# A change to a kernel

A Trainium2 kernel in raw Bass for eight cores. Each change is traced through the code before it is run; then its result is given, and at the end why.

## The inputs

From the reference program:

~~~python
kernel_name = 'mk_seq_postln_d1_jaxref_2048_3afae4'
def setup_inputs(seed: int = 0):
    np.random.seed(seed)
    _w = jnp.asarray
    def _L0_attn_setup():
        import jax, jax.numpy as jnp
        import numpy as np
        DIM = 2048
        N_HEADS = 32
        N_KV_HEADS = 8
        HEAD_DIM = 64
        REPEATS = N_HEADS // N_KV_HEADS
        SLIDING_WINDOW = 1024
        EPS = 1e-06
        B, T = (2, 2048)
        def _alibi_slopes(n):
            r = 2.0 ** (-8.0 / n)
            return jnp.asarray([r ** i for i in range(n)], dtype=jnp.float32)
        def _rms_norm(x, w, eps):
            var = jnp.mean(x * x, axis=-1, keepdims=True)
            return x * jax.lax.rsqrt(var + eps) * w
        key = jax.random.key(seed)
        ks = jax.random.split(key, 6)
        s = 0.02
        return {'x': jax.random.normal(ks[0], (B, T, DIM), jnp.float32), 'wq': jax.random.normal(ks[1], (N_HEADS * HEAD_DIM, DIM), jnp.float32) * s, 'wk': jax.random.normal(ks[2], (N_KV_HEADS * HEAD_DIM, DIM), jnp.float32) * s, 'wv': jax.random.normal(ks[3], (N_KV_HEADS * HEAD_DIM, DIM), jnp.float32) * s, 'wo': jax.random.normal(ks[4], (DIM, N_HEADS * HEAD_DIM), jnp.float32) * s, 'q_norm_w': jnp.ones((N_HEADS * HEAD_DIM,), jnp.float32), 'k_norm_w': jnp.ones((N_KV_HEADS * HEAD_DIM,), jnp.float32)}
    _L0_attn_in = _L0_attn_setup()
    def _L0_ffn_setup():
        import jax, jax.numpy as jnp
        import numpy as np
        NUM_EXPERTS = 8
        TOP_K = 2
        ROUTED_SCALE = 1.0
        D_MODEL = 2048
        D_FFN = 1408
        key = jax.random.key(seed)
        ks = jax.random.split(key, 8)
        s = 0.02
        return {'hidden_states': jax.random.normal(ks[0], (2, 1024, D_MODEL), jnp.float32), 'gate_w': jax.random.normal(ks[1], (NUM_EXPERTS, D_MODEL), jnp.float32) * s, 'w_gate': jax.random.normal(ks[2], (NUM_EXPERTS, D_MODEL, D_FFN), jnp.float32) * s, 'w_up': jax.random.normal(ks[3], (NUM_EXPERTS, D_MODEL, D_FFN), jnp.float32) * s, 'w_down': jax.random.normal(ks[4], (NUM_EXPERTS, D_FFN, D_MODEL), jnp.float32) * s, 'sw_gate': jax.random.normal(ks[5], (D_MODEL, D_FFN), jnp.float32) * s, 'sw_up': jax.random.normal(ks[6], (D_MODEL, D_FFN), jnp.float32) * s, 'sw_down': jax.random.normal(ks[7], (D_FFN, D_MODEL), jnp.float32) * s}
    _L0_ffn_in = _L0_ffn_setup()
    _d = {
        "L0_attn_x": _L0_attn_in["x"],
        "L0_attn_wq": _L0_attn_in["wq"],
        "L0_attn_wk": _L0_attn_in["wk"],
        "L0_attn_wv": _L0_attn_in["wv"],
        "L0_attn_wo": _L0_attn_in["wo"],
        "L0_attn_q_norm_w": _L0_attn_in["q_norm_w"],
        "L0_attn_k_norm_w": _L0_attn_in["k_norm_w"],
        "L0_ffn_gate_w": _L0_ffn_in["gate_w"],
        "L0_ffn_w_gate": _L0_ffn_in["w_gate"],
        "L0_ffn_w_up": _L0_ffn_in["w_up"],
        "L0_ffn_w_down": _L0_ffn_in["w_down"],
        "L0_ffn_sw_gate": _L0_ffn_in["sw_gate"],
        "L0_ffn_sw_up": _L0_ffn_in["sw_up"],
        "L0_ffn_sw_down": _L0_ffn_in["sw_down"],
    }
    _x0 = _d["L0_attn_x"]
    _d["L0_attn_x"] = jax.random.normal(jax.random.fold_in(jax.random.key(seed), 1), (1, 8192, 2048), dtype=_x0.dtype)
    del _x0
    return _d
~~~

## The kernel

This version passes the check below. Parts that the changes do not touch are left out, as marked.

~~~python
import numpy as np
from contextlib import ExitStack
import concourse.bacc as bacc
import concourse.bass as bass
import concourse.mybir as mybir
from concourse.bass import IndirectOffsetOnAxis as IOA
from concourse.bass_utils import run_bass_kernel_spmd
F32 = mybir.dt.float32
BF16 = mybir.dt.bfloat16
I32 = mybir.dt.int32
AF = mybir.ActivationFunctionType
ALU = mybir.AluOpType
AX = mybir.AxisListType
NCORE = 8
TC = 1024
TEXT = 2048
D = 2048
NH = 32
NKV = 8
DH = 64
WIN = 1024
DFF = 1408
NE = 8
NT = TC // 128
NS = TEXT // 128
ND = D // 128
NF = DFF // 128
SLOPES = [float(2.0 ** (-0.25 * h)) for h in range(NH)]
ARENA_BYTES = 211968
NI = NE + 3
CAP = 512
NSLOT = NI * CAP
MAINS = list(range(NE))
SPILLS = list(range(NE, NI))
ORDER = [0, 1, 2, 8, 3, 4, 9, 5, 6, 10, 7]
NPRE0, NPRE1, NPRE2 = 8, 32, 36
PRE_GU = [(e, NF - 1) for e in range(NE)] + [(e, 5) for e in range(2, NE)]
NPRE = 4 * NE + len(PRE_GU)
RT_W = 304
RT_COLS = ((0, 64), (64, 128), (128, 136), (136, 160), (160, 184), (184, 298))
R_MKB, R_DL, R_POS, R_PKI, R_SPI, R_CNT = 21, 22, 37, 53, 73, 80
class Tick:
    def __init__(self, sem):
        self.sem = sem
        self.n = 0
    def up(self):
        self.n += 1
        return self.sem
def build_nc():
    nc = bacc.Bacc("TRN2", target_bir_lowering=False)
    st = ExitStack()
    def din(n, s):
        return nc.dram_tensor(n, s, F32, kind="ExternalInput").ap()
    def dtmp(n, s):
        return nc.dram_tensor(n, s, BF16, kind="Internal").ap()
    XT = din("xt", [NS, 128, D])
    XO = din("xo", [TC, D])
    WKT = din("wkt", [128, ND * 512])
    WVT = din("wvt", [128, ND * 512])
    WQT = din("wqt", [128, ND * D])
    WOT = din("wot", [128, ND * D])
    QNW = din("qnw", [128, D])
    KNW = din("knw", [128, 512])
    GWT = din("gwt", [128, ND * NE])
    WGU = din("wgu", [(NE + 1) * NF * 128, 32 * 128])
    WDN = din("wdn", [(NE + 1) * 4 * 128, NF * 512])
    WGU_H = WGU.rearrange("r (h c) -> (r h) c", h=2)
    WDN_Q = WDN.rearrange("r (h c) -> (r h) c", h=4)
    WGU_B = dtmp("wgu_b", [len(PRE_GU), 128, 32 * 128])
    WDN_B = dtmp("wdn_b", [NE, 4, 128, NF * 512])
    KX = din("kx", [6, TEXT])
    QX = din("qx", [NH, 6, TC])
    QXD = dtmp("qx_b", [NH, 6, TC])
    TCON = din("tcon", [NH, TC])
    SELK = din("selk", [NKV, NH])
    MASKS = din("masks", [128, 256])
    LTRI = din("ltri", [128, 128])
    RTAB = din("rtab", [128, RT_W])
    TOKV = nc.dram_tensor("tokv", [128, 32], I32, kind="ExternalInput").ap()
    TABI = nc.dram_tensor("tabi", [NSLOT, 2], I32, kind="ExternalInput").ap()
    TAB = nc.dram_tensor("slot_table", [NSLOT, 2], I32, kind="Internal").ap()
    Y1D = dtmp("y1d", [TC, D])
    PK = dtmp("pk", [2 * TC, D])
    IDF = din("identf", [128, 128])
    Y = nc.dram_tensor("y", [TC, D], F32, kind="ExternalOutput").ap()
    arena = st.enter_context(
        nc.sbuf_tensor("arena", [128, ARENA_BYTES], mybir.dt.uint8))
    abase = nc.lookup_mloc(arena).addr
    def sb(name, off, shape, dtype):
        return nc.alloc_sbuf_tensor_at(name, shape, dtype, offset=abase + off)
    def sem(name):
        return st.enter_context(nc.semaphore(name))
    RA, RB, RC, RD, RE = 10240, 79872, 113664, 146432, 179200
# ... lines 94 to 96 left out
    small = sb("small", 1792, [128, 72], F32)
    bns = sb("bns", 2112, [128, 24], F32)
    aggr = sb("aggr", 2240, [128, 2], F32)
# ... lines 100 to 103 left out
    gg12 = sb("gg12", 2752, [128, 16], F32)
# ... lines 105 to 117 left out
    KTA = sb("KTA", RA, [128, NKV * TEXT], BF16)
    VA = sb("VA", 43008, [128, NS * 4 * 192], BF16)
# ... lines 120 to 130 left out
    QTA = [sb(f"QTA{i}", 100352 + 2048 * i, [128, TC], BF16)
           for i in range(4)]
    F = [sb(f"F{i}", 108544 + 2048 * i, [128, TC], BF16) for i in range(4)]
    X = [sb(f"X{i}", 116736 + 4096 * i, [128, TC], F32) for i in range(2)]
    DEN = [sb(f"DEN{i}", 124928 + 4096 * i, [128, TC], F32)
# ... lines 136 to 138 left out
    WO_EARLY = 8
    woT = [sb(f"woT{i}", RE + 4096 * i if i < 8 else 67584 + 4096 * (i - 8),
              [128, D], BF16) for i in range(ND)]
    ACC = [sb(f"ACC{i}", 43008 + 8192 * i if i < 3 else
# ... lines 143 to 157 left out
    mkb = sb("mkb", 1280, [128, 64], BF16)
    LTb = sb("LTb", 768, [128, 128], BF16)
    assert off <= 9344
    ygT = [sb(f"ygT{i}", RA + 16384 * ((i + 1) % 2), [128, ND * CAP], BF16)
           for i in range(2)]
    hTs = [sb(f"hTs{i}", 67584 + 2048 * i, [128, TC], BF16)
           for i in range(NF)]
    hT = [sb(f"hT{i}", 67584 + 1024 * i, [128, CAP], BF16)
          for i in range(NF)]
    Ygt = [sb(f"Ygt{i}", 90112 + 4096 * i, [128, D], BF16) for i in range(2)]
    gs = [sb(f"gs{i}", 98304 + 1024 * i, [128, 512], BF16) for i in range(2)]
    gu = [sb(f"gu{i}", RD + 8192 * i, [128, 32 * 128], BF16)
          for i in range(4)]
    wd = [sb(f"wd{i}", RE + 11264 * i, [128, NF * 512], BF16)
          for i in range(2)]
    Dsb = [sb(f"Dsb{i}", (201728, 205824, 78848, 82944)[i], [128, D], BF16)
           for i in range(4)]
    rload = [sb(f"rload{i}", RD + 8192 * i, [128, 2 * D], BF16)
             for i in range(3)]
    pst = ExitStack()
    def psum(name, shape, dtype=F32):
        return pst.enter_context(nc.psum_tensor(name, shape, dtype))
# ... lines 180 to 189 left out
    for i in range(3):
        pst.enter_context(nc.psum_tensor(f"skip{i}", [128, TC], F32))
# ... lines 192 to 199 left out
    pd = [psum(f"pd{i}", [128, 512]) for i in range(3)]
# ... lines 201 to 269 left out
    s_gd = sem("y1_normed")
# ... lines 271 to 276 left out
    s_rd = sem("route_dve")
    s_gu = [sem(f"gate_up_ld{i}") for i in range(4)]
    s_wd = [sem(f"down_ld{i}") for i in range(2)]
    s_gt = [sem(f"gathered{i}") for i in range(2)]
    s_gtp = sem("g_transposed")
    s_gev = sem("g_evac")
    s_eg = sem("gate_proj")
    s_eu = sem("up_proj")
    s_es = sem("silu_set")
    s_eh = sem("h_set")
    s_ed = sem("down_proj")
    s_ee = sem("down_evac")
    s_sa = sem("shared_added")
    s_sc = [sem(f"pk_stored{i}") for i in range(4)]
    s_rl = [sem(f"pk_ld{i}") for i in range(3)]
    s_fd = sem("final_dve")
    s_fa = sem("final_act")
    s_fy = sem("y_ready")
    s_out = sem("y_stored")
    KTv = KTA[:].rearrange("p (k s) -> p k s", s=TEXT)
    VAv = VA[:].rearrange("p (j k c) -> p j k c", k=4, c=192)
    qnv = qn[:].rearrange("p (j t c) -> p j t c", t=NT, c=128)
    y1v = y1T[:].rearrange("p (a t) -> p a t", t=TC)
    NP = NI + 1
    def v_of(pos, fc):
        return 2 * fc if pos == 0 else 2 * NF + NF * (pos - 1) + fc
    def v_done(k):
        return 2 * (k + 1) if k < NF else k + 1 + NF
    def m_of(pos, q, a):
        return 8 * q + a if pos == 0 else 32 + 16 * (pos - 1) + 4 * q + a
    def m_done(d):
        return 8 * (d + 1) if d < 4 else 32 + 4 * (d - 3)
    def spilled(pos):
        return pos > 0 and ORDER[pos - 1] >= NE
    def gu_need(k):
        return sum(32 if spilled(i // NF) else 16
                   for i in range(k % 4, k + 1, 4))
    def wd_need(d):
        return sum(64 if spilled(i // 4) else 16
                   for i in range(d % 2, d + 1, 2))
    def col(pos):
        return 4 * ORDER[pos - 1]
    def transposes(e, pb, src, half):
        for i in range(7):
            dc = 8 * half + i
            e.transpose(pb[:, 128 * i:128 * (i + 1)],
                        src[:, 128 * dc:128 * (dc + 1)], idb[:])
        dc = 8 * half + 7
        return e.transpose(pb[:, 896:1024], src[:, 128 * dc:128 * (dc + 1)],
                           idb[:])
    def kv_of(s):
        return 2 * (s // 8) + s % 2
# ... lines 329 to 341 left out
    def squares(g):
        if g == 0:
            return [(7, 1)]
        if g == 1:
            return [(0, 0)]
        return [(g - 2, 1), (g - 1, 0)]
    def cast_parts(i):
        if i < 4 * NE:
            r = 128 * i
            return WDN_B[i // 4, i % 4], WDN[r:r + 128, :]
        ex, fc = PRE_GU[i - 4 * NE]
        r = 128 * (NF * ex + fc)
        return WGU_B[i - 4 * NE], WGU[r:r + 128, :]
    def pool_casts(e, first, last):
        for i in range(first, min(last, NPRE)):
            if i >= 4:
                e.wait_ge(s_wcx[i % 4], 16 * (i // 4))
            dst, src = cast_parts(i)
            e.dma_start(dst, src).then_inc(s_wcx[i % 4], 16)
    bound = {}
    def load_gu(e, pos, fc):
        k = NF * pos + fc
        b = k % 4
        if k >= 4:
            e.wait_ge(s_eu, v_done(k - 4))
        inst = ORDER[pos - 1] if pos else NE
        if pos and inst >= NE:
            c = 2 * ((inst - NE) * NF + fc)
            for h in range(2):
                e.indirect_dma_start(
                    gu[b][:, 2048 * h:2048 * (h + 1)], None, WGU_H,
                    IOA(spidx[:, c + h:c + h + 1], 0),
                    bounds_check=bound["gu"], oob_is_err=False
                ).then_inc(s_gu[b], 16)
        elif (inst, fc) in PRE_GU:
            i = PRE_GU.index((inst, fc))
            n = 4 * NE + i
            e.wait_ge(s_wcx[n % 4], 16 * (n // 4 + 1))
            e.dma_start(gu[b][:], WGU_B[i]).then_inc(s_gu[b], 16)
        else:
            r = 128 * (NF * inst + fc)
            e.dma_start(gu[b][:], WGU[r:r + 128, :]).then_inc(s_gu[b], 16)
    def load_down(e, pos, q):
        d = 4 * pos + q
        b = d % 2
        if d >= 2:
            e.wait_ge(s_ed, m_done(d - 2))
        inst = ORDER[pos - 1] if pos else NE
        if pos and inst >= NE:
            c = 6 * NF + 4 * ((inst - NE) * 4 + q)
            for h in range(4):
                e.indirect_dma_start(
                    wd[b][:, 1408 * h:1408 * (h + 1)], None, WDN_Q,
                    IOA(spidx[:, c + h:c + h + 1], 0),
                    bounds_check=bound["wd"], oob_is_err=False
                ).then_inc(s_wd[b], 16)
        elif pos:
            n = 4 * inst + q
            e.wait_ge(s_wcx[n % 4], 16 * (n // 4 + 1))
            e.dma_start(wd[b][:], WDN_B[inst, q]).then_inc(s_wd[b], 16)
        else:
            r = 128 * (4 * NE + q)
            e.dma_start(wd[b][:], WDN[r:r + 128, :]).then_inc(s_wd[b], 16)
    def gather(e, pos, a):
        g = 4 * (pos - 1) + a
        if g >= 2:
            e.wait_ge(s_gtp, 2 * (g - 1))
        c = col(pos) + a
        e.indirect_dma_start(
            Ygt[a % 2][:], None, Y1D, IOA(idxall[:, 2 * c:2 * c + 1], 0),
            bounds_check=bound["y1"], oob_is_err=False
        ).then_inc(s_gt[a % 2], 16)
    def scatter(e, pos, a):
        e.wait_ge(s_ee, m_of(pos, 3, a) - 31)
        c = col(pos) + a
        e.indirect_dma_start(
            PK, IOA(idxall[:, 2 * c + 1:2 * c + 2], 0), Dsb[a][:], None,
            bounds_check=bound["pk"], oob_is_err=False
        ).then_inc(s_sc[a], 16)
    def pool_program(e):
# ... lines 422 to 464 left out
        for fc in range(4):
# ... lines 466 to 478 left out
        for fc in range(4, NF):
# ... lines 480 to 482 left out
        e.wait_ge(s_tkl, 16)
        e.wait_ge(s_rd, R_SPI)
        gather(e, 1, 0)
        gather(e, 1, 1)
        for pos in range(NP):
            load_down(e, pos, 0)
            load_down(e, pos, 1)
            if pos + 1 < NP:
                load_gu(e, pos + 1, 0)
            if pos == 0:
                gather(e, 1, 2)
            load_down(e, pos, 2)
            if pos + 1 < NP:
                load_gu(e, pos + 1, 1)
            if pos == 0:
                gather(e, 1, 3)
            load_down(e, pos, 3)
            for fc in range(2, NF if pos + 1 < NP else 0):
                load_gu(e, pos + 1, fc)
                if fc in (2, 3, 7, 9) and pos + 2 < NP:
                    gather(e, pos + 2, (0, 0, 0, 1, 0, 0, 0, 2, 0, 3)[fc])
                if fc == 4 and pos >= 1:
                    for a in range(4):
                        scatter(e, pos, a)
        for a in range(4):
            scatter(e, NP - 1, a)
    def sync_program(e):
        e.dma_start(kwb[:], KNW).then_inc(s_kwl, 16)
        e.dma_start(idf[:], IDF).then_inc(s_idf, 16)
        e.dma_start(selk[:], SELK).then_inc(s_sel, 16)
        e.wait_ge(s_vmm, NT)
        e.dma_start(qwb[:], QNW).then_inc(s_qwl, 16)
        e.dma_start(tcon[:], TCON).then_inc(s_tcl, 16)
        e.dma_start(TAB, TABI).then_inc(s_tki, 16)
        e.wait_ge(s_mev, NT)
        e.wait_ge(s_qxc, 16)
        e.dma_start(QXD[:, 4, :], r_all).then_inc(s_qxw, 16)
        e.wait_ge(s_qxw, 16)
        for s in range(NH):
            if s >= 4:
                e.wait_ge(s_as, 9 * (s - 3))
            else:
                e.wait_ge(s_qmm, 4 * NT)
            e.dma_start(QTA[s % 4][64:70, :], QXD[s]
                        ).then_inc(s_qxl[s % 4], 16)
        e.wait_ge(s_qsc, 4 * NT)
        e.dma_start(rtab[:], RTAB).then_inc(s_rtl, 16)
        e.dma_start(tokv[:], TOKV).then_inc(s_rtl, 16)
        e.wait_ge(s_ao, ND)
        for t in range(NT):
            e.dma_start(ACC[t][:], XO[128 * t:128 * (t + 1), :]
                        ).then_inc(s_xl[t // 2], 16)
        for t in range(NT):
            e.wait_ge(s_ybf, t + 1)
            e.dma_start(Y1D[128 * t:128 * (t + 1), :], ybf[:]
                        ).then_inc(s_y1d, 16)
        e.wait_ge(s_tks, 256)
        e.dma_start(idxall[:].rearrange("p (a c) -> p a c", c=2),
                    TAB.rearrange("(a p) c -> p a c", p=128)
                    ).then_inc(s_tkl, 16)
        for a in range(4):
            e.wait_ge(s_sc[a], 16 * NI)
        e.wait_ge(s_eu, v_done(NF * NP - 1))
        for t in range(NT):
            if t >= 3:
                e.wait_ge(s_fd, 8 * (t - 3) + 2)
            e.dma_start(rload[t % 3][:],
                        PK[256 * t:256 * (t + 1), :]
                        .rearrange("(p j) d -> p (j d)", j=2)
                        ).then_inc(s_rl[t % 3], 16)
            if t >= 2:
                e.wait_ge(s_fy, t - 1)
                e.dma_start(Y[128 * (t - 2):128 * (t - 1), :], ACC[t - 2][:]
                            ).then_inc(s_out, 16)
        for t in range(NT - 2, NT):
            e.wait_ge(s_fy, t + 1)
            e.dma_start(Y[128 * t:128 * (t + 1), :], ACC[t][:]
                        ).then_inc(s_out, 16)
        e.wait_ge(s_out, 16 * NT)
    def pe_program(e):
        e.wait_ge(s_idb, 16)
        for j in range(NS + 1):
# ... lines 565 to 728 left out
        def shared_gate_up(fc):
            b = fc % 4
            e.wait_ge(s_gu[b], 16 * (fc // 4 + 1))
            for th in range(2):
                v = v_of(0, fc) + th
                if v >= 2:
                    e.wait_ge(s_es, v - 1)
                for a in range(ND):
                    i = e.matmul(pG[v % 2][:],
                                 gu[b][:, 128 * a:128 * (a + 1)],
                                 y1v[:, a, 512 * th:512 * (th + 1)],
                                 start=(a == 0), stop=(a == ND - 1))
                i.then_inc(s_eg, 1)
                if v >= 2:
                    e.wait_ge(s_eh, v - 1)
                for a in range(ND):
                    i = e.matmul(pU[v % 2][:],
                                 gu[b][:, 2048 + 128 * a:2176 + 128 * a],
                                 y1v[:, a, 512 * th:512 * (th + 1)],
                                 start=(a == 0), stop=(a == ND - 1))
                i.then_inc(s_eu, 1)
        def gathered_transposed(pos, h):
            a, half = h // 2, h % 2
            if half == 0:
                e.wait_ge(s_gt[a % 2], 16 * (2 * (pos - 1) + a // 2 + 1))
            n = 8 * (pos - 1) + h
            if n >= 1:
                e.wait_ge(s_gev, n)
            transposes(e, ptE, Ygt[a % 2], half).then_inc(s_gtp, 1)
        shared_gate_up(0)
        e.wait_ge(s_lt, 16)
        e.wait_ge(s_rd, R_MKB)
        e.matmul(pL[:, 64:128], LTb[:], mkb[:], start=True, stop=True)
        e.matmul(pL[:, 128:192], ones_b[:], mkb[:], start=True, stop=True
                 ).then_inc(s_rp, 1)
        for fc in range(1, NF):
            shared_gate_up(fc)
        e.wait_ge(s_eh, 2 * NF)
        e.wait_ge(s_rd, R_POS)
        for q in range(4):
            e.wait_ge(s_wd[q % 2], 16 * (q // 2 + 1))
            for t in range(NT):
                m = m_of(0, q, t)
                if m >= 3:
                    e.wait_ge(s_sa, m - 2)
                for fc in range(NF):
                    i = e.matmul(pd[m % 3][:],
                                 hTs[fc][:, 128 * t:128 * (t + 1)],
                                 wd[q % 2][:, 512 * fc:512 * (fc + 1)],
                                 start=(fc == 0), stop=(fc == NF - 1))
                i.then_inc(s_ed, 1)
                if t % 4 == 3:
                    gathered_transposed(1, m // 4)
        one = e.alloc_register("one")
        e.reg_mov(one, 1)
        sizes = [e.alloc_register(f"size{i}") for i in range(5)]
        shapes = [e.shape_register(i) for i in range(5)]
        for pos in range(1, NP):
# ... lines 787 to 791 left out
                e.move_shape([shapes[i]],
                             [[(one, sizes[i])] + [(one, one)] * 3])
            e.wait_ge(s_gev, 8 * pos)
            yT = ygT[pos % 2]
            for fc in range(NF):
                k = NF * pos + fc
                b = k % 4
# ... lines 799 to 810 left out
                for a in range(ND):
                    i = e.matmul(
# ... lines 813 to 816 left out
                        start=(a == 0), stop=(a == ND - 1))
                i.then_inc(s_eu, 1)
                if 2 <= fc < 10 and pos + 1 < NP:
                    gathered_transposed(pos + 1, fc - 2)
            e.wait_ge(s_eh, v_of(pos, NF - 1) + 1)
            for q in range(4):
                d = 4 * pos + q
                e.wait_ge(s_wd[d % 2], wd_need(d))
                for a in range(4):
                    m = m_of(pos, q, a)
                    if m < 35:
                        e.wait_ge(s_sa, m - 2)
                    else:
                        e.wait_ge(s_ee, m - 34)
                    for fc in range(NF):
                        i = e.matmul(
                            pd[m % 3][:].shape_from_register(shapes[1 + a]),
                            hT[fc][:, 128 * a:128 * (a + 1)],
                            wd[d % 2][:, 512 * fc:512 * (fc + 1)]
                            .shape_from_register(shapes[1 + a]),
                            start=(fc == 0), stop=(fc == NF - 1))
                    i.then_inc(s_ed, 1)
    def act_program(e):
        e.wait_ge(s_set, 1)
        for j in range(NS):
            e.wait_ge(s_kmm, j + 1)
# ... lines 843 to 906 left out
        def silu(v):
            e.wait_ge(s_eg, v + 1)
            if v >= 2:
                e.wait_ge(s_eh, v - 1)
            e.activation(gs[v % 2][:], pG[v % 2][:], AF.Silu
                         ).then_inc(s_es, 1)
        for v in range(2 * NF):
            silu(v)
        for pos in range(1, NP):
            for fc in range(NF):
                silu(v_of(pos, fc))
            for q in range(4):
                for a in range(4):
# ... lines 920 to 923 left out
                    e.activation(Dsb[a][:, 512 * q:512 * (q + 1)],
                                 pd[m % 3][:], AF.Copy).then_inc(s_ee, 1)
        for t in range(NT):
            e.wait_ge(s_fd, 8 * t + 7)
            e.activation(small[:, 24:25], aggr[:, 1:2], AF.Sqrt,
                         bias=epsc[:, 1:2]).then_inc(s_fa, 1)
    def route(e):
        r = rt
        n = [0]
        def done(i, name=None):
            n[0] += 1
            i.then_inc(s_rd, 1)
            assert name is None or name == n[0], n
        def own():
            e.wait_ge(s_rd, n[0])
        def te(ap):
            return ap.rearrange("p (t e) -> p t e", e=NE)
        def over_t(ap):
            return ap.unsqueeze(1).broadcast_to([128, NT, NE])
        def over_e(ap):
            return ap.unsqueeze(2).broadcast_to([128, NT, NE])
# ... lines 945 to 985 left out
        done(e.tensor_tensor(r["pos"][:], pL[:, 64:128], r["bs"][:, 0:64],
                             ALU.add), R_POS)
# ... lines 988 to 1030 left out
        def by_k(ap):
            return ap.rearrange("p (k e) -> p k e", e=NE)
        def over_k(ap):
            return ap.unsqueeze(1).broadcast_to([128, 3, NE])
# ... lines 1035 to 1081 left out
        done(e.tensor_scalar(cf[:, :, 1:5], cf[:, :, 1:5], 1.0, None,
                             ALU.add))
        own()
        done(e.tensor_copy(cnt[:], r["cf"][:, 0:5 * NI]), R_CNT)
    def dve_program(e):
        e.memset(ones_b[:], 1.0)
        e.memset(ones8[:], 1.0)
# ... lines 1089 to 1190 left out
        def queries(jt):
            e.wait_ge(s_ttp, jt + 1)
            for b in range(2):
                i = e.tensor_copy(QTA[(2 * jt + b) % 4][0:64, :],
                                  pTQ[64 * b:64 * (b + 1), :])
            i.then_inc(s_tev, 1)
# ... lines 1197 to 1263 left out
        def gathered_copied(pos, h):
            a, half = h // 2, h % 2
            e.wait_ge(s_gtp, 8 * (pos - 1) + h + 1)
            e.tensor_copy(
                ygT[pos % 2][:].rearrange("p (a s) -> p a s", s=CAP)
                [:, 8 * half:8 * half + 8, 128 * a:128 * (a + 1)],
                ptE[:].rearrange("p (a s) -> p a s", s=128)
            ).then_inc(s_gev, 1)
        for fc in range(NF):
            for th in range(2):
                v = v_of(0, fc) + th
                e.wait_ge(s_eu, v + 1)
                e.wait_ge(s_es, v + 1)
                e.tensor_tensor(hTs[fc][:, 512 * th:512 * (th + 1)],
                                gs[v % 2][:], pU[v % 2][:], ALU.mult
                                ).then_inc(s_eh, 1)
        for q in range(4):
            for t in range(NT):
                m = m_of(0, q, t)
                e.wait_ge(s_ed, m + 1)
                acc = ACC[t][:, 512 * q:512 * (q + 1)]
                e.tensor_tensor(acc, acc, pd[m % 3][:], ALU.add
                                ).then_inc(s_sa, 1)
                if t % 4 == 3:
                    gathered_copied(1, m // 4)
        for pos in range(1, NP):
            for fc in range(NF):
                v = v_of(pos, fc)
                e.wait_ge(s_eu, v + 1)
                e.wait_ge(s_es, v + 1)
                e.tensor_tensor(hT[fc][:], gs[v % 2][:], pU[v % 2][:],
                                ALU.mult).then_inc(s_eh, 1)
                if 2 <= fc < 10 and pos + 1 < NP:
                    gathered_copied(pos + 1, fc - 2)
        fd = Tick(s_fd)
        e.wait_ge(s_sa, 32)
        for t in range(NT):
            e.wait_ge(s_rl[t % 3], 16 * (t // 3 + 1))
            if t >= 1:
                e.wait_ge(s_fy, t)
            for j in range(2):
                if j == 1:
                    e.wait_ge(fd.sem, fd.n)
                e.scalar_tensor_tensor(
                    ACC[t][:], rload[t % 3][:, D * j:D * (j + 1)],
                    gg12[:, 2 * t + j:2 * t + j + 1], ACC[t][:],
                    ALU.mult, ALU.add).then_inc(fd.up(), 1)
            e.wait_ge(fd.sem, fd.n)
            for c in range(4):
                e.bn_stats(bns[:, 6 * c:6 * (c + 1)],
                           ACC[t][:, 512 * c:512 * (c + 1)]
                           ).then_inc(fd.up(), 1)
            e.wait_ge(fd.sem, fd.n)
            e.bn_aggr(aggr[:], bns[:]).then_inc(fd.up(), 1)
            e.wait_ge(s_fa, t + 1)
            e.reciprocal(small[:, 25:26], small[:, 24:25]
                         ).then_inc(fd.up(), 1)
            e.wait_ge(fd.sem, fd.n)
            e.tensor_scalar(ACC[t][:], ACC[t][:], aggr[:, 0:1],
                            small[:, 25:26], ALU.subtract, ALU.mult
                            ).then_inc(s_fy, 1)
    with nc.Block() as block:
        block.tensor(pe_program)
        block.scalar(act_program)
# ... lines 1328 to 1332 left out
def bf16_round(a):
    u = np.ascontiguousarray(a, dtype=np.float32).view(np.uint32)
    u = (u + 0x7FFF + ((u >> 16) & 1)) & 0xFFFF0000
    return u.astype(np.uint32).view(np.float32)
RT_W = 304
RT_COLS = ((0, 64), (64, 128), (128, 136), (136, 160), (160, 184), (184, 298))
R_MKB, R_DL, R_POS, R_PKI, R_SPI, R_CNT = 21, 22, 37, 53, 73, 80
def head_of(s):
    return 8 * (s // 8) + (s // 2) % 4 + 4 * (s % 2)
def host_consts(core):
    s = np.arange(TEXT)
    kx = np.zeros((6, TEXT), dtype=np.float32)
    kx[0:2] = 128.0 * (s // 128 - 8)
    kx[2:4] = s % 128
    kx[4] = 1.0
    if core == 0:
        kx[5, 0:TC] = -1e5
    slopes = np.array([SLOPES[head_of(i)] for i in range(NH)],
                      dtype=np.float32)
    hi = bf16_round(slopes)
    lo = bf16_round(slopes - hi)
    qx = np.zeros((NH, 6, TC), dtype=np.float32)
    qx[:, 0] = qx[:, 2] = hi[:, None]
    qx[:, 1] = qx[:, 3] = lo[:, None]
    qx[:, 5] = 1.0
    t = np.arange(TC, dtype=np.float32)
    tcon = np.ascontiguousarray(-slopes[:, None] * t[None, :])
    selk = np.zeros((NKV, NH), dtype=np.float32)
    for i in range(NH):
        selk[head_of(i) // 4, i] = -1.0
    ps = np.arange(128)[:, None]
    pt = np.arange(128)[None, :]
    masks = np.zeros((128, 256), dtype=np.float32)
    masks[:, 0:128] = np.where(ps > pt, -1e9, 0.0)
    masks[:, 128:256] = np.where(ps < pt, -1e9, 0.0)
    return dict(kx=kx, qx=qx, tcon=tcon, selk=selk, masks=masks,
                identf=np.eye(128, dtype=np.float32))
def host_moe_consts():
# ... lines 1371 to 1375 left out
    rtab[:, a:b] = np.tile(e8, NT)
    rtab[:, c:d] = np.tile(CAP * e8, NT)
# ... lines 1378 to 1380 left out
    rtab[:, f:g] = np.tile(e8, 3)
    a, b = RT_COLS[5]
    m, n = np.arange(2 * NF), np.arange(16)
    rtab[:, a:a + 6 * NF] = np.tile(256 * (m // 2) + m % 2, 3) + 2 * p
    rtab[:, a + 6 * NF:b] = np.tile(512 * (n // 4) + n % 4, 3) + 4 * p
# ... lines 1386 to 1392 left out
def _get_nc():
    if "nc" not in _nc_cache:
        _nc_cache["nc"] = build_nc()
    return _nc_cache["nc"]
def by_partition(w):
    n = w.shape[1]
    return np.ascontiguousarray(
        w.reshape(ND, 128, n).transpose(1, 0, 2).reshape(128, ND * n))
def gate_up_rows(wg, wu, sg, su):
    out = np.empty((NE + 1, NF, 128, 2, ND, 128), dtype=np.float32)
    for e in range(NE + 1):
        for i, w in enumerate((wg[e], wu[e]) if e < NE else (sg, su)):
            out[e, :, :, i] = (w.reshape(ND, 128, NF, 128)
                               .transpose(2, 1, 0, 3))
    return out.reshape((NE + 1) * NF * 128, 32 * 128)
def down_rows(wd, sd):
    out = np.empty((NE + 1, 4, 128, NF, 512), dtype=np.float32)
    for e in range(NE + 1):
        w = wd[e] if e < NE else sd
        out[e] = w.reshape(NF, 128, 4, 512).transpose(2, 1, 0, 3)
    return out.reshape((NE + 1) * 4 * 128, NF * 512)
# ... lines 1414 to 1452 left out
~~~

## The check

Each version is built for the chip and then run in the instruction-level simulator with its race detector on. The run must end, and the outputs must be finite and agree with the reference within bounds. A version can fail by a data race, a semaphore race, a deadlock, NaN or inf, wrong values, a read of memory that it has not written, or a refusal by the build. The simulator fills memory that was never written with NaN and refuses most reads of bytes that still belong to an earlier tile. The race detector takes semaphore waits and drains, with what follows from them, as order. Queue order serves between TensorE's matmuls and transposes, except in the row-tile case below; on another engine it does not order a compute instruction's write after an earlier compute instruction's read, whatever the distance. It also counts as data races, when nothing orders them, two engines on one PSUM bank and 32-partition quadrant, reads included; two matmuls from different row tiles of one tiling mode into one bank and quadrant; and two Pool instructions in which different Q7 cores both read or both write the same 16 partitions, the cores being counted from each operand's start partition. A wait on an engine's compute instruction covers its earlier compute instructions. Most reads of SBUF or PSUM bytes last written under another tensor's name are refused, padding included.

## Change 1, to the kernel above

~~~diff
--- before.py
+++ after.py
@@ -81,6 +81,7 @@
     TAB = nc.dram_tensor("slot_table", [NSLOT, 2], I32, kind="Internal").ap()
     Y1D = dtmp("y1d", [TC, D])
     PK = dtmp("pk", [2 * TC, D])
+    Y1F = nc.dram_tensor("y1_kept", [TC, D], F32, kind="Internal").ap()
     IDF = din("identf", [128, 128])
     Y = nc.dram_tensor("y", [TC, D], F32, kind="ExternalOutput").ap()
     arena = st.enter_context(
@@ -158,11 +159,11 @@
     mkb = sb("mkb", 1280, [128, 64], BF16)
     LTb = sb("LTb", 768, [128, 128], BF16)
     assert off <= 9344
-    ygT = [sb(f"ygT{i}", RA + 16384 * ((i + 1) % 2), [128, ND * CAP], BF16)
-           for i in range(2)]
+    ygT = [sb(f"ygT{i}", (10240, 26624, 43008)[i], [128, ND * CAP], BF16)
+           for i in range(3)]
     hTs = [sb(f"hTs{i}", 67584 + 2048 * i, [128, TC], BF16)
            for i in range(NF)]
-    hT = [sb(f"hT{i}", 67584 + 1024 * i, [128, CAP], BF16)
+    hT = [sb(f"hT{i}", 100352 + 1024 * i, [128, CAP], BF16)
           for i in range(NF)]
     Ygt = [sb(f"Ygt{i}", 90112 + 4096 * i, [128, D], BF16) for i in range(2)]
     gs = [sb(f"gs{i}", 98304 + 1024 * i, [128, 512], BF16) for i in range(2)]
@@ -170,10 +171,13 @@
           for i in range(4)]
     wd = [sb(f"wd{i}", RE + 11264 * i, [128, NF * 512], BF16)
           for i in range(2)]
-    Dsb = [sb(f"Dsb{i}", (201728, 205824, 78848, 82944)[i], [128, D], BF16)
+    sd = [sb(f"sd{i}", (111616, 122880, 134144, 43008)[i], [128, NF * 512],
+             BF16) for i in range(4)]
+    Dsb = [sb(f"Dsb{i}", (201728, 205824, 59392, 63488)[i], [128, D], BF16)
            for i in range(4)]
-    rload = [sb(f"rload{i}", RD + 8192 * i, [128, 2 * D], BF16)
-             for i in range(3)]
+    yk = [sb(f"yk{i}", RD + 8192 * i, [128, D], F32) for i in range(4)]
+    rload = [sb(f"rload{i}", 10240 + 8192 * i, [128, 2 * D], BF16)
+             for i in range(4)]
     pst = ExitStack()
     def psum(name, shape, dtype=F32):
         return pst.enter_context(nc.psum_tensor(name, shape, dtype))
@@ -277,6 +281,9 @@
     s_rd = sem("route_dve")
     s_gu = [sem(f"gate_up_ld{i}") for i in range(4)]
     s_wd = [sem(f"down_ld{i}") for i in range(2)]
+    s_sd = [sem(f"shared_down_ld{i}") for i in range(4)]
+    s_yk = [sem(f"y1_back{i}") for i in range(4)]
+    s_yp = sem("y1_parked")
     s_gt = [sem(f"gathered{i}") for i in range(2)]
     s_gtp = sem("g_transposed")
     s_gev = sem("g_evac")
@@ -288,31 +295,34 @@
     s_ee = sem("down_evac")
     s_sa = sem("shared_added")
     s_sc = [sem(f"pk_stored{i}") for i in range(4)]
-    s_rl = [sem(f"pk_ld{i}") for i in range(3)]
+    s_rl = [sem(f"pk_ld{i}") for i in range(4)]
     s_fd = sem("final_dve")
     s_fa = sem("final_act")
     s_fy = sem("y_ready")
-    s_out = sem("y_stored")
+    s_out = [sem(f"y_stored{i}") for i in range(4)]
     KTv = KTA[:].rearrange("p (k s) -> p k s", s=TEXT)
     VAv = VA[:].rearrange("p (j k c) -> p j k c", k=4, c=192)
     qnv = qn[:].rearrange("p (j t c) -> p j t c", t=NT, c=128)
     y1v = y1T[:].rearrange("p (a t) -> p a t", t=TC)
     NP = NI + 1
+    MR = 16 * NI
     def v_of(pos, fc):
         return 2 * fc if pos == 0 else 2 * NF + NF * (pos - 1) + fc
     def v_done(k):
         return 2 * (k + 1) if k < NF else k + 1 + NF
     def m_of(pos, q, a):
-        return 8 * q + a if pos == 0 else 32 + 16 * (pos - 1) + 4 * q + a
+        return 16 * (pos - 1) + 4 * q + a
     def m_done(d):
-        return 8 * (d + 1) if d < 4 else 32 + 4 * (d - 3)
+        return 4 * (d + 1)
+    def y_of(pos):
+        return 2 if pos == 1 else pos % 2
     def spilled(pos):
         return pos > 0 and ORDER[pos - 1] >= NE
     def gu_need(k):
         return sum(32 if spilled(i // NF) else 16
                    for i in range(k % 4, k + 1, 4))
     def wd_need(d):
-        return sum(64 if spilled(i // 4) else 16
+        return sum(64 if spilled(i // 4 + 1) else 16
                    for i in range(d % 2, d + 1, 2))
     def col(pos):
         return 4 * ORDER[pos - 1]
@@ -382,12 +392,12 @@
             r = 128 * (NF * inst + fc)
             e.dma_start(gu[b][:], WGU[r:r + 128, :]).then_inc(s_gu[b], 16)
     def load_down(e, pos, q):
-        d = 4 * pos + q
+        d = 4 * (pos - 1) + q
         b = d % 2
         if d >= 2:
             e.wait_ge(s_ed, m_done(d - 2))
-        inst = ORDER[pos - 1] if pos else NE
-        if pos and inst >= NE:
+        inst = ORDER[pos - 1]
+        if inst >= NE:
             c = 6 * NF + 4 * ((inst - NE) * 4 + q)
             for h in range(4):
                 e.indirect_dma_start(
@@ -395,13 +405,15 @@
                     IOA(spidx[:, c + h:c + h + 1], 0),
                     bounds_check=bound["wd"], oob_is_err=False
                 ).then_inc(s_wd[b], 16)
-        elif pos:
+        else:
             n = 4 * inst + q
             e.wait_ge(s_wcx[n % 4], 16 * (n // 4 + 1))
             e.dma_start(wd[b][:], WDN_B[inst, q]).then_inc(s_wd[b], 16)
-        else:
-            r = 128 * (4 * NE + q)
-            e.dma_start(wd[b][:], WDN[r:r + 128, :]).then_inc(s_wd[b], 16)
+    def load_shared_down(e, q):
+        if q == 3:
+            e.wait_ge(s_eu, v_of(2, 0))
+        r = 128 * (4 * NE + q)
+        e.dma_start(sd[q][:], WDN[r:r + 128, :]).then_inc(s_sd[q], 16)
     def gather(e, pos, a):
         g = 4 * (pos - 1) + a
         if g >= 2:
@@ -412,7 +424,7 @@
             bounds_check=bound["y1"], oob_is_err=False
         ).then_inc(s_gt[a % 2], 16)
     def scatter(e, pos, a):
-        e.wait_ge(s_ee, m_of(pos, 3, a) - 31)
+        e.wait_ge(s_ee, m_of(pos, 3, a) + 1)
         c = col(pos) + a
         e.indirect_dma_start(
             PK, IOA(idxall[:, 2 * c + 1:2 * c + 2], 0), Dsb[a][:], None,
@@ -484,19 +496,22 @@
         e.wait_ge(s_rd, R_SPI)
         gather(e, 1, 0)
         gather(e, 1, 1)
+        e.wait_ge(s_yp, 16 * NT)
         for pos in range(NP):
-            load_down(e, pos, 0)
-            load_down(e, pos, 1)
+            if pos >= 1:
+                load_down(e, pos, 0)
+                load_down(e, pos, 1)
             if pos + 1 < NP:
                 load_gu(e, pos + 1, 0)
-            if pos == 0:
-                gather(e, 1, 2)
-            load_down(e, pos, 2)
+            if pos >= 1:
+                load_down(e, pos, 2)
             if pos + 1 < NP:
                 load_gu(e, pos + 1, 1)
-            if pos == 0:
+            if pos >= 1:
+                load_down(e, pos, 3)
+            else:
+                gather(e, 1, 2)
                 gather(e, 1, 3)
-            load_down(e, pos, 3)
             for fc in range(2, NF if pos + 1 < NP else 0):
                 load_gu(e, pos + 1, fc)
                 if fc in (2, 3, 7, 9) and pos + 2 < NP:
@@ -504,6 +519,10 @@
                 if fc == 4 and pos >= 1:
                     for a in range(4):
                         scatter(e, pos, a)
+                if fc == 10 and spilled(pos + 1):
+                    load_shared_down(e, ORDER[pos] - NE)
+                if fc == 6 and pos + 1 == NP - 1:
+                    load_shared_down(e, 3)
         for a in range(4):
             scatter(e, NP - 1, a)
     def sync_program(e):
@@ -536,29 +555,48 @@
             e.wait_ge(s_ybf, t + 1)
             e.dma_start(Y1D[128 * t:128 * (t + 1), :], ybf[:]
                         ).then_inc(s_y1d, 16)
+            if t >= 1:
+                e.wait_ge(s_gd, t)
+                e.dma_start(Y1F[128 * (t - 1):128 * t, :], ACC[t - 1][:]
+                            ).then_inc(s_yp, 16)
+        e.wait_ge(s_gd, NT)
+        e.dma_start(Y1F[128 * (NT - 1):128 * NT, :], ACC[NT - 1][:]
+                    ).then_inc(s_yp, 16)
         e.wait_ge(s_tks, 256)
         e.dma_start(idxall[:].rearrange("p (a c) -> p a c", c=2),
                     TAB.rearrange("(a p) c -> p a c", p=128)
                     ).then_inc(s_tkl, 16)
+        e.wait_ge(s_eu, v_done(NF * NP - 1))
+        e.wait_ge(s_yp, 16 * NT)
+        for t in range(4):
+            e.dma_start(yk[t][:], Y1F[128 * t:128 * (t + 1), :]
+                        ).then_inc(s_yk[t], 16)
         for a in range(4):
             e.wait_ge(s_sc[a], 16 * NI)
-        e.wait_ge(s_eu, v_done(NF * NP - 1))
-        for t in range(NT):
+        for t in range(NT + 1):
+            if t < NT:
+                if t >= 4:
+                    e.wait_ge(s_fd, 8 * (t - 4) + 2)
+                e.dma_start(rload[t % 4][:],
+                            PK[256 * t:256 * (t + 1), :]
+                            .rearrange("(p j) d -> p (j d)", j=2)
+                            ).then_inc(s_rl[t % 4], 16)
             if t >= 3:
-                e.wait_ge(s_fd, 8 * (t - 3) + 2)
-            e.dma_start(rload[t % 3][:],
-                        PK[256 * t:256 * (t + 1), :]
-                        .rearrange("(p j) d -> p (j d)", j=2)
-                        ).then_inc(s_rl[t % 3], 16)
-            if t >= 2:
-                e.wait_ge(s_fy, t - 1)
-                e.dma_start(Y[128 * (t - 2):128 * (t - 1), :], ACC[t - 2][:]
-                            ).then_inc(s_out, 16)
-        for t in range(NT - 2, NT):
-            e.wait_ge(s_fy, t + 1)
-            e.dma_start(Y[128 * t:128 * (t + 1), :], ACC[t][:]
-                        ).then_inc(s_out, 16)
-        e.wait_ge(s_out, 16 * NT)
+                u = t - 3
+                e.wait_ge(s_fy, u + 1)
+                e.dma_start(Y[128 * u:128 * (u + 1), :], yk[u % 4][:]
+                            ).then_inc(s_out[u % 4], 16)
+                if u + 4 < NT:
+                    e.wait_ge(s_out[u % 4], 16)
+                    e.dma_start(yk[u % 4][:],
+                                Y1F[128 * (u + 4):128 * (u + 5), :]
+                                ).then_inc(s_yk[u % 4], 16)
+        for u in range(NT - 2, NT):
+            e.wait_ge(s_fy, u + 1)
+            e.dma_start(Y[128 * u:128 * (u + 1), :], yk[u % 4][:]
+                        ).then_inc(s_out[u % 4], 16)
+        for i in range(4):
+            e.wait_ge(s_out[i], 32)
     def pe_program(e):
         e.wait_ge(s_idb, 16)
         for j in range(NS + 1):
@@ -761,24 +799,12 @@
         e.matmul(pL[:, 64:128], LTb[:], mkb[:], start=True, stop=True)
         e.matmul(pL[:, 128:192], ones_b[:], mkb[:], start=True, stop=True
                  ).then_inc(s_rp, 1)
+        e.wait_ge(s_yp, 16 * NT)
         for fc in range(1, NF):
             shared_gate_up(fc)
-        e.wait_ge(s_eh, 2 * NF)
-        e.wait_ge(s_rd, R_POS)
-        for q in range(4):
-            e.wait_ge(s_wd[q % 2], 16 * (q // 2 + 1))
-            for t in range(NT):
-                m = m_of(0, q, t)
-                if m >= 3:
-                    e.wait_ge(s_sa, m - 2)
-                for fc in range(NF):
-                    i = e.matmul(pd[m % 3][:],
-                                 hTs[fc][:, 128 * t:128 * (t + 1)],
-                                 wd[q % 2][:, 512 * fc:512 * (fc + 1)],
-                                 start=(fc == 0), stop=(fc == NF - 1))
-                i.then_inc(s_ed, 1)
-                if t % 4 == 3:
-                    gathered_transposed(1, m // 4)
+            if fc in (8, 10):
+                for h in range(4):
+                    gathered_transposed(1, h + (4 if fc == 10 else 0))
         one = e.alloc_register("one")
         e.reg_mov(one, 1)
         sizes = [e.alloc_register(f"size{i}") for i in range(5)]
@@ -792,7 +818,7 @@
                 e.move_shape([shapes[i]],
                              [[(one, sizes[i])] + [(one, one)] * 3])
             e.wait_ge(s_gev, 8 * pos)
-            yT = ygT[pos % 2]
+            yT = ygT[y_of(pos)]
             for fc in range(NF):
                 k = NF * pos + fc
                 b = k % 4
@@ -820,14 +846,12 @@
                     gathered_transposed(pos + 1, fc - 2)
             e.wait_ge(s_eh, v_of(pos, NF - 1) + 1)
             for q in range(4):
-                d = 4 * pos + q
+                d = 4 * (pos - 1) + q
                 e.wait_ge(s_wd[d % 2], wd_need(d))
                 for a in range(4):
                     m = m_of(pos, q, a)
-                    if m < 35:
-                        e.wait_ge(s_sa, m - 2)
-                    else:
-                        e.wait_ge(s_ee, m - 34)
+                    if m >= 3:
+                        e.wait_ge(s_ee, m - 2)
                     for fc in range(NF):
                         i = e.matmul(
                             pd[m % 3][:].shape_from_register(shapes[1 + a]),
@@ -836,6 +860,21 @@
                             .shape_from_register(shapes[1 + a]),
                             start=(fc == 0), stop=(fc == NF - 1))
                     i.then_inc(s_ed, 1)
+        for t in range(NT):
+            for q in range(4):
+                if t == 0:
+                    e.wait_ge(s_sd[q], 16)
+                m = MR + 4 * t + q
+                if m - 3 < MR:
+                    e.wait_ge(s_ee, m - 2)
+                else:
+                    e.wait_ge(s_sa, m - 2 - MR)
+                for fc in range(NF):
+                    i = e.matmul(pd[m % 3][:],
+                                 hTs[fc][:, 128 * t:128 * (t + 1)],
+                                 sd[q][:, 512 * fc:512 * (fc + 1)],
+                                 start=(fc == 0), stop=(fc == NF - 1))
+                i.then_inc(s_ed, 1)
     def act_program(e):
         e.wait_ge(s_set, 1)
         for j in range(NS):
@@ -1265,10 +1304,11 @@
             a, half = h // 2, h % 2
             e.wait_ge(s_gtp, 8 * (pos - 1) + h + 1)
             e.tensor_copy(
-                ygT[pos % 2][:].rearrange("p (a s) -> p a s", s=CAP)
+                ygT[y_of(pos)][:].rearrange("p (a s) -> p a s", s=CAP)
                 [:, 8 * half:8 * half + 8, 128 * a:128 * (a + 1)],
                 ptE[:].rearrange("p (a s) -> p a s", s=128)
             ).then_inc(s_gev, 1)
+        e.wait_ge(s_yp, 16 * NT)
         for fc in range(NF):
             for th in range(2):
                 v = v_of(0, fc) + th
@@ -1277,15 +1317,9 @@
                 e.tensor_tensor(hTs[fc][:, 512 * th:512 * (th + 1)],
                                 gs[v % 2][:], pU[v % 2][:], ALU.mult
                                 ).then_inc(s_eh, 1)
-        for q in range(4):
-            for t in range(NT):
-                m = m_of(0, q, t)
-                e.wait_ge(s_ed, m + 1)
-                acc = ACC[t][:, 512 * q:512 * (q + 1)]
-                e.tensor_tensor(acc, acc, pd[m % 3][:], ALU.add
-                                ).then_inc(s_sa, 1)
-                if t % 4 == 3:
-                    gathered_copied(1, m // 4)
+            if fc in (8, 10):
+                for h in range(4):
+                    gathered_copied(1, h + (4 if fc == 10 else 0))
         for pos in range(1, NP):
             for fc in range(NF):
                 v = v_of(pos, fc)
@@ -1296,22 +1330,30 @@
                 if 2 <= fc < 10 and pos + 1 < NP:
                     gathered_copied(pos + 1, fc - 2)
         fd = Tick(s_fd)
-        e.wait_ge(s_sa, 32)
         for t in range(NT):
-            e.wait_ge(s_rl[t % 3], 16 * (t // 3 + 1))
+            acc = yk[t % 4]
+            e.wait_ge(s_yk[t % 4], 16 * (t // 4 + 1))
+            for q in range(4):
+                n = 4 * t + q
+                e.wait_ge(s_ed, MR + n + 1)
+                part = acc[:, 512 * q:512 * (q + 1)]
+                e.tensor_tensor(part, part, pd[(MR + n) % 3][:], ALU.add
+                                ).then_inc(s_sa, 1)
+            e.wait_ge(s_sa, 4 * t + 4)
+            e.wait_ge(s_rl[t % 4], 16 * (t // 4 + 1))
             if t >= 1:
                 e.wait_ge(s_fy, t)
             for j in range(2):
                 if j == 1:
                     e.wait_ge(fd.sem, fd.n)
                 e.scalar_tensor_tensor(
-                    ACC[t][:], rload[t % 3][:, D * j:D * (j + 1)],
-                    gg12[:, 2 * t + j:2 * t + j + 1], ACC[t][:],
+                    acc[:], rload[t % 4][:, D * j:D * (j + 1)],
+                    gg12[:, 2 * t + j:2 * t + j + 1], acc[:],
                     ALU.mult, ALU.add).then_inc(fd.up(), 1)
             e.wait_ge(fd.sem, fd.n)
             for c in range(4):
                 e.bn_stats(bns[:, 6 * c:6 * (c + 1)],
-                           ACC[t][:, 512 * c:512 * (c + 1)]
+                           acc[:, 512 * c:512 * (c + 1)]
                            ).then_inc(fd.up(), 1)
             e.wait_ge(fd.sem, fd.n)
             e.bn_aggr(aggr[:], bns[:]).then_inc(fd.up(), 1)
@@ -1319,7 +1361,7 @@
             e.reciprocal(small[:, 25:26], small[:, 24:25]
                          ).then_inc(fd.up(), 1)
             e.wait_ge(fd.sem, fd.n)
-            e.tensor_scalar(ACC[t][:], ACC[t][:], aggr[:, 0:1],
+            e.tensor_scalar(acc[:], acc[:], aggr[:, 0:1],
                             small[:, 25:26], ALU.subtract, ALU.mult
                             ).then_inc(s_fy, 1)
     with nc.Block() as block:
~~~

### Trace

1. Hunks in order.
- `Y1F`: new fp32 DRAM tensor.
- `ygT`: three buffers at 10240, 26624, 43008. `hT` moves to 100352..111616.
- `sd`: 111616, 122880, 134144, 43008. `Dsb[2:4]` move to 59392 and 63488. `yk` is laid over `gu`; `rload` has four buffers at 10240..43008.
- New semaphores `s_sd`, `s_yk`, `s_yp`; `s_out` splits in four; `s_rl` grows to four.
- `m_of` and `m_done` start at pos 1; `y_of` is new; `wd_need` shifts by one pos.
- Pool: shared down weights load late, and `scatter` counts from zero.
- Sync: y1 is parked in `Y1F`, then read back to `yk`.
- PE: the shared down projection moves from before pos 1 to after pos 11; the pos 1 transposes move to fc 8 and 10.
- DVE: copies follow; the shared adds move into the final loop.

2. SBUF regions. `hTs` is 67584..90112 and must now live to the end. `hT` starts at 100352, after `gs` ends; `Dsb[3]` ends at 67584; `ygT[2]` is 43008..59392, where `Dsb[2]` begins. `sd[2]` ends at 145408, below RD = 146432. Nothing printed overlaps `hTs` while it lives. The middle lines of the `ACC` placement are left out.

3. Does parking release ACC safely? Sync waits `s_gd` and copies each `ACC[t]`; eight DMAs give 128, and every waiter asks for the full `16 * NT`. PE waits before fc 1, DVE before the `hTs` loop, Pool before its main loop. ACT's first Dsb write follows `s_ed` from PE, hence the same wait. The increments of `s_gd` are left out; its name and the one-per-tile use fit.

4. Do the pos 1 transposes deadlock? After fc 8 PE needs gathers (1,0) and (1,1), issued before Pool's loop once `s_tkl` and `R_SPI` hold; the parking comes before sync's wait on `s_tks`, so no circle forms there. Gather (1,2) follows `load_gu(1,1)`, k = 12, which waits `s_eu` >= v_done(8) = 18, met by the end of fc 8's matmuls. It also waits `s_gtp` >= 2, and (1,3) waits 4; PE's four transposes after fc 8 give 4. DVE copies after its own fc 8. PE goes on to 9 and 10. It runs.

5. Does removing `e.wait_ge(s_rd, R_POS)` expose pL's bank? The gathers wait `e.wait_ge(s_rd, R_SPI)`, 73 > 37, and PE's transposes wait `s_gt`. All pd writes come later. Closed by that chain. The removed `s_eh` wait is covered by `e.wait_ge(s_eh, v_of(pos, NF - 1) + 1)`.

6. y1T against `ygT[0]`: the pos 2 copies wait on `s_gtp` of transposes issued after the shared gate/up matmuls; the Trainium skill's TensorE page says matmuls complete in program order. `sd[3]` over `ygT[2]` waits `s_eu` >= v_of(2,0) = 33, that is v 0..32 complete, so pos 1 has finished reading. Closed.

7. Counters. pos 1 gives m 0..15, pos 11 ends at 175, MR = 176. `wd_need(0)` is 16, and d = 12 (pos 4, spilled) adds 64. PE m = 3 waits `s_ee` >= 1; m = 178 waits 176; m = 179 waits `s_sa` >= 1. DVE waits `s_ed` >= MR + n + 1. ACT's lines 920 to 923 are left out; only their buffer and `m % 3` use show.

8. What did the removed block supply besides results? It wrote each pd bank with all 512 columns:
`e.matmul(pd[m % 3][:], ... wd[q % 2][:, 512 * fc:512 * (fc + 1)], ...)` for 32 groups. So pd[0], pd[1] and pd[2] were full before pos 1. Now the first writers are the routed groups:
`pd[m % 3][:].shape_from_register(shapes[1 + a])`.
The shape is `[(one, sizes[i])] + [(one, one)] * 3`, so the column count is a runtime number. ACT reads the whole bank regardless: `e.activation(Dsb[a][:, 512 * q:512 * (q + 1)], pd[m % 3][:], AF.Copy)`.

9. How large is the size? The register loads and most of `cf` are left out. The last operation on `cf[:, :, 1:5]` adds 1.0, one count per token tile a; this fits one column for an empty tile and 512 for a used one. A fixed 512 would need no register. Unused tiles then leave old columns, which ACT copies and the scatter drops by its bounds check.

10. First trips at pos 1, expert 0, q = 0. m = 0, a = 0: pd[0], tokens 0..127, full. m = 1, a = 1: pd[1], full if the expert has over 128 tokens. m = 2, a = 2: pd[2], full only if it has over 256. Each core has 1024 tokens with top 2 of 8 experts: 2048 / 8 = 256 on average. So on about half of the cores expert 0 should have 256 or fewer, and PE writes only a sliver of pd[2]. ACT then reads the other columns of pd[2].

11. Who wrote those columns under the name pd? The printed code has no earlier writer of pd; the left-out PE lines 565 to 728 might have one, but pd is declared beside the MoE banks. The bytes hold earlier PSUM tensors' data, or nothing. m = 3, a = 3 reuses pd[0], already full; m = 5, a = 1 fills pd[2]. So m = 2 is the exposed read.

12. Does the same happen to pG and pU? Shared gate/up writes all 512 columns of both pairs first: still there. Closed.

13. Tail. `rload` over `ygT[0:2]` waits `s_eu` >= v_done(131) = 143, all of them. t = 4 waits `s_fd` >= 2. Output u = 0 waits `s_fy` 1, then `s_out[0]` 16 before yk[0] is reloaded; each `s_out[i]` ends at 32. `8 * t + 7` still matches two, four and one ticks. Sound.

14. Weighing. Ordering and semaphores hold. The removed shared down projection had also been the initial full write of the pd banks. Expected first failure: ACT's copy of pd[2] at pos 1, q 0, a 2, on a core where expert 0 has at most 256 tokens, reading PSUM columns not written under pd. It depends on the counts and on the hidden size formula, but over eight cores it is likely.

Verdict before the run: it reads memory that it has not written, or goes out of bounds (chance of passing: 17 in 100).

### Result

The version read memory that it had not written, or went out of bounds.

~~~text
RuntimeError: Attempt to read data for psum tensor pd2 (id: 33) accessed memory that's potentially conflicting with
  - AOps1 (line 183, 
~~~

## Trying a fix

Steps 8 to 11 found this fault. The message's pd2 is the pd[2] of m = 2, and AOps1, declared at line 183, is the earlier owner of the bank that step 11 left open. The message is cut after that line number.

~~~diff
--- before.py
+++ after.py
@@ -806,4 +806,7 @@
                 for h in range(4):
                     gathered_transposed(1, h + (4 if fc == 10 else 0))
+        for i in range(3):
+            e.matmul(pd[i][:], LTb[:], y1v[:, 0, 0:512],
+                     start=True, stop=True)
         one = e.alloc_register("one")
         e.reg_mov(one, 1)
~~~

Three matmuls now write every column of all pd banks with finite values, before any group of runtime width. Queue order holds the PE writes, the shared loop's waits on `s_es` and `s_eh` cover ACT's and DVE's older reads, and the `s_gt` chain covers R_POS. LTb and y1T are still live there, and no count changes. The remaining risk is a second fault in the moved buffers, whose neighbours are partly left out. Chance of passing: 77 in 100.

The patched version passed the check.

The run confirms that writing all three banks in full before pos 1 lets the version pass; it was not run on a chip. The patch ends the refused read at the cost of three matmuls. The narrow routed groups still leave the same columns unwritten and ACT still copies them; the patch only makes those columns pd's own finite values, as they were before the change. Line 183 of the failing version, which the try calls the place of AOps1's declaration, is the helper's `return pst.enter_context(nc.psum_tensor(name, shape, dtype))`; the call that names AOps1 is not printed. That LTb is still intact and AOps1's older readers are ordered rests partly on left-out lines.

## Why change 1 failed

The rule comes from the check's text: most reads of bytes last written under another tensor's name are refused. Before the change, the shared down projection at pos 0 filled all three pd banks at full width, so whatever a narrow routed group left untouched was still pd's own data.

On a chip this is likely harmless: stale columns belong to unused slots, whose rows `scatter` drops with `oob_is_err=False`. The size formula and the table defaults are left out, and a chip was not run.

The trace in hindsight. Step 8 decided it by asking what the removed block had supplied besides results. For the columns read from pd2, the result closes step 11's doubt whether the left-out PE lines wrote pd first, and whether the bytes held old data or nothing. Step 9's size rule of one or 512 columns, and so step 10's threshold of 256 tokens, remain a guess resting on left-out lines, though the result fits it. Step 7 left ACT's lines 920 to 923 open. The patched version passed, so the check found no second fault behind the first.

To carry over. When a change removes or delays a write to a buffer whose bytes another tensor held before, check whether the writes that remain ahead of each read, with their runtime shapes, together cover everything that the read takes.
